# A change to a kernel

A Trainium2 kernel in Tile for eight cores. Each change is traced through the code before it is run; then its result is given, and at the end why.

## The inputs

From the reference program:

~~~python
kernel_name = 'mk_seq_postln_d1_jaxref_r8_45a0e1'
~~~

The reference program's inputs, by name, type and shape, before any split over the cores:

~~~text
L0_attn_x: bfloat16 [2, 1024, 128]
L0_attn_w_qkv: bfloat16 [128, 384]
L0_attn_q_scale: bfloat16 [8]
L0_attn_k_scale: bfloat16 [8]
L0_attn_w_proj: bfloat16 [128, 128]
L0_attn_b_proj: bfloat16 [128]
L0_ffn_w1_w: bfloat16 [512, 128]
L0_ffn_w1_s: bfloat16 [512]
L0_ffn_w2_w: bfloat16 [512, 128]
L0_ffn_w2_s: bfloat16 [512]
L0_ffn_h1_w: bfloat16 [512, 512]
L0_ffn_h1_s: bfloat16 [512]
L0_ffn_h2_w: bfloat16 [512, 512]
L0_ffn_h2_s: bfloat16 [512]
L0_ffn_w3_w: bfloat16 [128, 512]
L0_ffn_w3_s: bfloat16 [128]
~~~

## The kernel

This version passes the check below.

~~~python
from contextlib import ExitStack
import numpy as np
import ml_dtypes
import concourse.bass as bass
from concourse import mybir
from concourse.kernels.custom_comms.operand import get_peer_info
from concourse.libnrt import ArmIdentity
BF = mybir.dt.bfloat16
F32 = mybir.dt.float32
ACT = mybir.ActivationFunctionType
ALU = mybir.AluOpType
ET = mybir.EngineType
N = 1024
C = 128
G8 = [list(range(8))]
SAFE = 15.0
LNEXP = "natural_log_exp_and_others"
def input_shard_spec():
    return {"L0_attn_x": ("core_a", ("core_b", "hbm"), None)}
def _consts():
    bf = ml_dtypes.bfloat16
    p = np.arange(128)
    freqs = 1.0 / 1250 ** (np.arange(4, dtype=np.float32) / 4)
    cols = np.arange(N)
    blk, r = cols // 256, cols % 256
    tok = blk * 256 + 2 * (r % 128) + r // 128
    ang = np.outer(freqs[p % 4], tok.astype(np.float32)).astype(np.float32)
    cos = np.cos(ang)
    sin = np.sin(ang) * np.where((p % 8) < 4, -1.0, 1.0)[:, None]
    rope = np.stack([cos.reshape(128, 4, 256), sin.reshape(128, 4, 256)], axis=2)
    onesbd = np.zeros((128, 4, 32))
    for j in range(4):
        onesbd[:, j, 8 * j:8 * j + 8] = 1
    mask = ((p[:, None] % 32) // 8 == np.arange(4)[None, :]).astype(np.float32)
    second = np.concatenate([onesbd.reshape(128, 128), mask], axis=1)
    return rope.astype(bf), second.astype(bf)
def _route_to_rank0(arm, n, places):
    if not places:
        for k in range(n):
            a = ArmIdentity(k, n=n)
            places[a.node_id_4, a.logical] = a.pa
    rank0 = places[arm.node_id_4, arm.logical - arm.logical % 8]
    return get_peer_info(arm.pa, rank0)
def kernel(tc, ins, outs):
    nc = tc.nc
    x = ins["L0_attn_x"]
    out = outs[0]
    rope_np, second_np = _consts()
    rope_d = nc.inline_tensor(rope_np, "rope_tab")
    second_d = nc.inline_tensor(second_np, "second_tab")
    with (
        tc.tile_pool(name="const", bufs=1) as cp,
        tc.tile_pool(name="work", bufs=2) as wp,
        tc.tile_pool(name="psM", bufs=1, space=bass.MemoryType.PSUM) as psM,
        tc.manual_schedule(engines={ET.PE, ET.Activation, ET.DVE, ET.SP}),
    ):
        qks = [cp.tile([128, 1], BF, name=f"qks{i}") for i in range(2)]
        eps_hi = float(np.float32(8e-6).astype(ml_dtypes.bfloat16))
        epsq = cp.tile([1, 2, 128], BF, name="epsq")
        for i, v in enumerate((eps_hi, 8e-6 - eps_hi)):
            nc.vector.memset(epsq[:, i, :], v)
        ones2 = cp.tile([1, 256], BF, name="ones2")
        nc.vector.memset(ones2[:], 1.0)
        for t in qks:
            nc.vector.memset(t[:], 0.0)
        xown = cp.tile([128, 2, C], BF, name="xown")
        nc.sync.dma_start(out=xown[:], in_=x[0, :, :].rearrange("(p j) f -> p j f", j=2))
        wqkv = cp.tile([128, 384], BF, name="wqkv")
        nc.sync.dma_start(out=wqkv[:], in_=ins["L0_attn_w_qkv"][:, :])
        nc.sync.dma_start(out=qks[0][0:8, :], in_=ins["L0_attn_q_scale"][:].unsqueeze(1))
        nc.scalar.preload_act_table_set(LNEXP)
        grp = nc.scalar.snap(nc.scalar.partition_id() % 4)
        cos, sin = [cp.tile([128, 256], BF, name=f"rope{i}") for i in range(2)]
        rope = [cos[:], sin[:]]
        nc.scalar.dma_start(out=sin[:], in_=rope_d[:, bass.ds(grp, 1), 1, :].squeeze(1))
        nc.scalar.dma_start(out=cos[:], in_=rope_d[:, bass.ds(grp, 1), 0, :].squeeze(1))
        nc.scalar.dma_start(out=qks[1][0:8, :], in_=ins["L0_attn_k_scale"][:].unsqueeze(1))
        second = cp.tile([128, 132], BF, name="second")
        onesbd = second[:, 0:128].rearrange("p (j m) -> p j m", j=4)
        mask = second[:, 128:132]
        identt = cp.tile([128, 128], BF, name="identt")
        ident = identt[:]
        nc.gpsimd.memset(ident.bitcast(mybir.dt.uint32), 0)
        nc.gpsimd.affine_select(out=ident, in_=ident, compare_op=ALU.not_equal, fill=1.0, base=0,
                                pattern=[[-1, 128]], channel_multiplier=1)
        blk1 = cp.tile([128, 16, 8], BF, name="blk1")
        nc.gpsimd.memset(blk1[:], 1.0)
        nc.gpsimd.affine_select(out=blk1[:], in_=blk1[:], compare_op=ALU.is_ge, fill=0.0, base=0,
                                pattern=[[-8, 16], [0, 8]], channel_multiplier=1)
        nc.gpsimd.affine_select(out=blk1[:], in_=blk1[:], compare_op=ALU.is_ge, fill=0.0, base=7,
                                pattern=[[8, 16], [0, 8]], channel_multiplier=-1)
        blockones = blk1[:].rearrange("p b d -> p (b d)")
        sel = cp.tile([128, 2, 16, 8], BF, name="sel")
        nc.gpsimd.tensor_copy(out=sel[:, 0], in_=ident[:, 0:8].unsqueeze(1).broadcast_to([128, 16, 8]))
        for h in range(2):
            src = ident[:, 4 - 4 * h:8 - 4 * h].unsqueeze(1).broadcast_to([128, 16, 4])
            nc.gpsimd.tensor_copy(out=sel[:, 1, :, 4 * h:4 * h + 4], in_=src)
        vbd = cp.tile([128, 8, 544], BF, name="vbd")
        nc.gpsimd.memset(vbd[:, 4:8, :].bitcast(mybir.dt.uint32), 0)
        zero = cp.tile([128, 512], BF, name="zero")
        nc.vector.memset(zero[:], 0.0)
        e0 = float(np.float32((C * 1e-5) ** 0.5 * (1 - 2 ** -8)).astype(ml_dtypes.bfloat16))
        eps_cols = (e0, (C * 1e-5 - e0 * e0) ** 0.5)
        mhalf = cp.tile([128, 1], F32, name="mhalf")
        nc.vector.memset(mhalf[:], -0.5)
        ones1 = cp.tile([128, 128], BF, name="ones1")
        nc.vector.memset(ones1[:], 1.0)
        nc.vector.memset(vbd[:, 0:4, :], 0.0)
        nc.vector.memset(second[:, 0:2], 0.0)
        nc.sync.dma_start(out=second[:], in_=second_d[:, :])
        vpid = nc.vector.partition_id()
        base = vpid // 4 * 4
        slots = [nc.vector.snap(base + (vpid + i) % 4) for i in range(1, 4)]
        def vslot(kt):
            return (vbd[:, kt, :].rearrange("p (j c) -> p j c", j=4)[:, :, 0:128]
                    .rearrange("p j (g m) -> p j g m", m=32)[:, :, :, 0:8])
        def warm(n, tag="pv", cols=512, pw=None):
            pw = psM.tile([128, 512], F32, name="pw", tag=tag) if pw is None else pw
            for i in range(n):
                nc.tensor.matmul(pw[:, 0:cols], lhsT=zero[:, 0:128], rhs=zero[:, 0:cols], start=True, stop=True)
            return pw
        kmine = cp.tile([128, 256], BF, name="kmine")
        vmine = cp.tile([128, 2, 128], BF, name="vmine")
        kev = cp.tile([128, 8, 256], BF, name="kev")
        vev = cp.tile([128, 8, 256], BF, name="vev")
        kT = cp.tile([128, 3, 256], BF, name="kT")
        qbd = cp.tile([128, 4, 256], BF, name="qbd")
        xT = cp.tile([128, 256], BF, name="xT")
        scal = [cp.tile([128, 10], F32, name=f"scal{i}") for i in range(2)]
        psI = [tc.tile_pool(name=f"psI{i}", bufs=1, space=bass.MemoryType.PSUM) for i in range(2)]
        banks = [p.__enter__() for p in psI]
        def bankI(i, nm, cols=256):
            return banks[i].tile([128, cols], F32, name=nm)
        pqr, pmq, pv0 = bankI(0, "pqr"), bankI(0, "pmq"), bankI(0, "pv0", 266)
        pkr, psw, pmk = bankI(1, "pkr"), bankI(1, "psw", 266), bankI(1, "pmk")
        for pm in (pmq, pmk):
            for i in range(2):
                nc.tensor.matmul(pm[:], lhsT=epsq[:, i, :], rhs=ones2[:], start=(i == 0), stop=False)
        warm(1, "pv", 192, warm(1, "pv", 376))
        pt = psM.tile([128, 256], BF, name="pt", tag="m")
        for j in range(2):
            nc.tensor.transpose(pt[:, j * 128:(j + 1) * 128], xown[:, j, :], ident)
        warm(1, "pv", 96, warm(1, "pv", 512))
        nc.vector.tensor_copy(out=xT[:], in_=pt[:])
        wsw = cp.tile([128, 256], BF, name="wsw")
        wv = wqkv[:, 0:256].rearrange("p (h t d) -> p h t d", t=2, d=4)
        wd = wsw[:].rearrange("p (h t d) -> p h t d", t=2, d=4)
        for t in range(2):
            nc.vector.tensor_copy(out=wd[:, :, t, :], in_=wv[:, :, 1 - t, :])
        def scale_columns(i):
            for s in range(2):
                nc.tensor.matmul((pv0, psw)[i][:, 256 + s:257 + s], lhsT=sel[:, s].rearrange("d r e -> d (r e)"),
                                 rhs=qks[i][:], start=True, stop=True)
            nc.tensor.matmul((pv0, psw)[i][:, 258:266], lhsT=qks[i][:].broadcast_to([128, 128]), rhs=ident[:, 0:8],
                             start=True, stop=True)
        def read_scales(i):
            nc.vector.tensor_copy(out=scal[i][:], in_=(pv0, psw)[i][:, 256:266])
        def project(dst, w):
            nc.tensor.matmul(dst[:, 0:256], lhsT=w, rhs=xT[:], start=True, stop=True)
        project(pqr, wqkv[:, 0:128])
        scale_columns(0)
        pswq = psM.tile([128, 256], F32, name="pswq", tag="m")
        project(pswq, wsw[:, 0:128])
        project(pkr, wqkv[:, 128:256])
        project(psw, wsw[:, 128:256])
        def wt(nm, dt=BF):
            return wp.tile([128, 256], dt, name=nm)
        sqk, sqq, t1k, t2k, t1q, t2q = (wt(n) for n in ("sqk", "sqq", "t1k", "t2k", "t1q", "t2q"))
        a1q, uk, uq, rsk, rsq, qn = (wt(n) for n in ("a1q", "uk", "uq", "rsk", "rsq", "qn"))
        lnk, lnq = wt("lnk", F32), wt("lnq", F32)
        full, ha, hb = slice(0, 256), slice(0, 128), slice(128, 256)
        nc.scalar.activation(out=sqq[:], in_=pqr[:], func=ACT.Square)
        read_scales(0)
        nc.scalar.activation(out=a1q[:], in_=pqr[:], func=ACT.Copy, scale=scal[0][:, 0:1])
        nc.scalar.activation(out=sqk[:], in_=pkr[:], func=ACT.Square)
        nc.tensor.matmul(pmq[:], lhsT=blockones, rhs=sqq[:], start=False, stop=True)
        scale_columns(1)
        pw = warm(1, "pv", 352)
        nc.tensor.matmul(pmk[:], lhsT=blockones, rhs=sqk[:], start=False, stop=True)
        def stt(o, a, i, sw, cs):
            nc.vector.scalar_tensor_tensor(out=o[:, cs], in0=a[:, cs], scalar=scal[i][:, sw:sw + 1],
                                           in1=rope[sw][:, cs], op0=ALU.mult, op1=ALU.mult)
        def tt(o, a, b, cs, op=ALU.mult):
            nc.vector.tensor_tensor(out=o[:, cs], in0=a[:, cs], in1=b[:, cs], op=op)
        def rinv(rs, ln, pm, cs):
            nc.scalar.activation(out=ln[:, cs], in_=pm[:, cs], func=ACT.Ln, scale=0.125)
            nc.scalar.activation(out=rs[:, cs], in_=ln[:, cs], func=ACT.Exp, scale=-0.5)
        def spread(j):
            nc.vector.tensor_scalar(out=qbd[:, j, :], in0=qn[:], scalar1=mask[:, j:j + 1], scalar2=None, op0=ALU.mult)
        rinv(rsq, lnq, pmq, full)
        rinv(rsk, lnk, pmk, ha)
        stt(t2q, pswq, 0, 1, full)
        nc.vector.tensor_tensor(out=t1q[:], in0=a1q[:], in1=cos[:], op=ALU.mult)
        read_scales(1)
        warm(1, pw=pw)
        for j in range(2):
            nc.tensor.matmul(pv0[:, j * 128:(j + 1) * 128], lhsT=xT[:, j * 128:(j + 1) * 128],
                             rhs=wqkv[:, 256:384], start=True, stop=True)
        warm(4, pw=pw)
        nc.scalar.activation(out=vmine[:].rearrange("p j f -> p (j f)"), in_=pv0[:, 0:256], func=ACT.Copy)
        rinv(rsk, lnk, pmk, hb)
        qsqr = cp.tile([1, 2, 2, 4], F32, name="qsqr")
        for i in range(2):
            row = scal[i][0:1, 2:10].rearrange("o (h d) -> o h d", h=2)
            nc.gpsimd.tensor_tensor(out=qsqr[:, i], in0=row, in1=row, op=ALU.mult)
        qpr = cp.tile([1, 2, 2, 4], F32, name="qpr")
        nc.gpsimd.tensor_tensor(out=qpr[:], in0=qsqr[:, 0].unsqueeze(2).broadcast_to([1, 2, 2, 4]),
                                in1=qsqr[:, 1].unsqueeze(1).broadcast_to([1, 2, 2, 4]), op=ALU.mult)
        bound = cp.tile([1, 1], F32, name="bound")
        tt(uq, t1q, t2q, full, ALU.add)
        stt(t2k, psw, 1, 1, ha)
        stt(t1k, pkr, 1, 0, ha)
        tt(qn, uq, rsq, full)
        nc.vector.tensor_reduce(out=bound[:], in_=qpr[:], axis=mybir.AxisListType.XYZ, op=ALU.max)
        nc.gpsimd.tensor_tensor(out=uk[:, ha], in0=t1k[:, ha], in1=t2k[:, ha], op=ALU.add)
        spread(0)
        spread(1)
        tt(kmine, uk, rsk, ha)
        stt(t2k, psw, 1, 1, hb)
        stt(t1k, pkr, 1, 0, hb)
        spread(2)
        tt(uk, t1k, t2k, hb, ALU.add)
        spread(3)
        tt(kmine, uk, rsk, hb)
        for kt in range(2):
            nc.vector.tensor_copy(out=vslot(kt), in_=vmine[:, kt, :].rearrange("p (g j m) -> p j g m", g=4, j=4))
        for p in reversed(psI):
            p.__exit__(None, None, None)
        with tc.collective(replica_groups=G8, shared_outs=[vev[:], kev[:]], sems=2) as cc:
            cc.remote_dma_broadcast_einops(vev[:], vmine[:].rearrange("p j f -> p (j f)"), remote_sem=cc.sems[0],
                                           repeat="R p f -> S p R f")
            cc.remote_dma_broadcast_einops(kev[:], kmine[:], remote_sem=cc.sems[1], repeat="R p f -> S p R f")
            cc.wait_inc(cc.sems[0], 16, acquire=[vev[:]])
            cc.wait_inc(cc.sems[1], 16, acquire=[kev[:]])
        def load(shape, nm, src, eng=nc.sync):
            t = cp.tile(shape, BF, name=nm)
            eng.dma_start(out=t[:], in_=src)
            return t
        wproj = load([128, C], "wproj", ins["L0_attn_w_proj"][:, :])
        bproj = load([1, C], "bproj", ins["L0_attn_b_proj"][None, :])
        w12 = cp.tile([128, 2, 4, 128], BF, name="w12")
        hh = cp.tile([128, 2, 4, 512], BF, name="hh")
        sraw = cp.tile([128, 4, 4], BF, name="sraw")
        for i, nm in enumerate(("w1", "w2", "h1", "h2")):
            nc.sync.dma_start(out=sraw[:, i, :], in_=ins["L0_ffn_" + nm + "_s"][:].rearrange("(p a) -> p a", a=4))
        s3 = load([128, 1], "s3", ins["L0_ffn_w3_s"][:].unsqueeze(1))
        for i, nm in enumerate(("w1", "w2")):
            nc.sync.dma_start(out=w12[:, i], in_=ins["L0_ffn_" + nm + "_w"][:, :].rearrange("(p a) i -> p a i", a=4))
        nc.vector.memset(hh[:, 0, 0, 0:1], 0.0)
        for i, nm in enumerate(("h1", "h2")):
            nc.sync.dma_start(out=hh[:, i], in_=ins["L0_ffn_" + nm + "_w"][:, :].rearrange("(p a) i -> p a i", a=4))
        w3 = cp.tile([128, 512], BF, name="w3")
        for h in range(2):
            nc.sync.dma_start(out=w3[:, 256 * h:256 * h + 256], in_=ins["L0_ffn_w3_w"][:, 256 * h:256 * h + 256])
        def attend(slow):
            stack = ExitStack()
            ap_ = stack.enter_context(tc.tile_pool(name="aconst", bufs=1))
            aw = stack.enter_context(tc.tile_pool(name="awork", bufs=2))
            app = stack.enter_context(tc.tile_pool(name="apbuf", bufs=4))
            psS_cm = [tc.tile_pool(name=f"psS{i}", bufs=1, space=bass.MemoryType.PSUM) for i in range(2)]
            psS = [p.__enter__() for p in psS_cm]
            gath = []
            for b in range(2):
                t = ap_.tile([128, 3 + b, 256], BF, name=f"gath{b}")
                nc.gpsimd.memset(t[:].bitcast(mybir.dt.uint32), 0)
                gath.append(t)
            sf = ap_.tile([128, 4, 4], F32, name="sf")
            s3f = ap_.tile([128, 1], F32, name="s3f")
            w12s = ap_.tile([128, 2, 4, 128], BF, name="w12s")
            hs = ap_.tile([128, 2, 4, 512], BF, name="hs")
            w3s = ap_.tile([128, 512], BF, name="w3s")
            w12T = ap_.tile([128, 2, 4, 128], BF, name="w12T")
            hT = ap_.tile([128, 2, 4, 4, 128], BF, name="hT")
            w3T = ap_.tile([128, 4, 128], BF, name="w3T")
            wprojc = ap_.tile([128, 1, 128], BF, name="wprojc")
            bprojc = ap_.tile([128, 1, 130], BF, name="bprojc")
            epsrow = ap_.tile([128, 130], BF, name="epsrow")
            identc = ap_.tile([128, 128], BF, name="identc")
            def wtrans(srcs, dst):
                ptw = psM.tile([128, 1024], BF, name="ptw", tag="m")
                for i, s in enumerate(srcs):
                    nc.tensor.transpose(ptw[:, i * 128:(i + 1) * 128], s, ident)
                nc.vector.tensor_copy(out=dst, in_=ptw[:, 0:128 * len(srcs)])
            def scale_cols(dst, src, s):
                nc.vector.tensor_scalar(out=dst, in0=src, scalar1=s, scalar2=None, op0=ALU.mult)
            def kv_block(i):
                nc.vector.tensor_copy(out=kT[:, i, :], in_=kev[:, bass.ds(slots[i], 1), :].squeeze(1))
                for j in range(2):
                    src = vev[:, bass.ds(slots[i], 1), j * 128:(j + 1) * 128].squeeze(1)
                    nc.vector.tensor_copy(out=vslot(2 * i + 2 + j), in_=src.rearrange("p (g j m) -> p j g m", g=4, j=4))
            def f_scales():
                nc.vector.tensor_copy(out=sf[:], in_=sraw[:])
                nc.vector.tensor_copy(out=s3f[:], in_=s3[:])
                for i in range(2):
                    for a in range(4):
                        scale_cols(w12s[:, i, a, :], w12[:, i, a, :], sf[:, i, a:a + 1])
            def f_w12():
                wtrans([w12s[:, i, a, :] for i in range(2) for a in range(4)],
                       w12T[:].rearrange("p i a m -> p (i a m)"))
            def f_hs(i):
                def f():
                    for a in range(4):
                        scale_cols(hs[:, i, a, :], hh[:, i, a, :], sf[:, 2 + i, a:a + 1])
                return f
            def f_h(i, b):
                def f():
                    wtrans([hs[:, i, a, ib::4] for ib in (2 * b, 2 * b + 1) for a in range(4)],
                           hT[:, i, 2 * b:2 * b + 2].rearrange("p b a m -> p (b a m)"))
                return f
            def centre(dst, src, n, nm):
                parts = dst.shape[0]
                sm = ap_.tile([parts, n], F32, name=nm + "s")
                mn = ap_.tile([parts, n], F32, name=nm + "m")
                nc.vector.tensor_reduce(out=sm[:], in_=src, axis=mybir.AxisListType.X, op=ALU.add)
                nc.vector.tensor_scalar(out=mn[:], in0=sm[:], scalar1=1.0 / C, scalar2=None, op0=ALU.mult)
                for i in range(n):
                    nc.vector.tensor_scalar(out=dst[:, i, :], in0=src[:, i, :], scalar1=mn[:, i:i + 1], scalar2=None,
                                            op0=ALU.subtract)
            def f_w3s():
                scale_cols(w3s[:], w3[:], s3f[:])
            def f_w3():
                ptw = psM.tile([128, 4, 128], BF, name="ptw3", tag="m")
                for ib in range(4):
                    nc.tensor.transpose(ptw[:, ib, :], w3s[:, ib::4], ident)
                centre(w3T[:], ptw[:], 4, "cw")
            def f_proj():
                centre(wprojc[:], wproj[:].unsqueeze(1), 1, "cp")
                nc.vector.memset(bprojc[:], 0.0)
                centre(bprojc[0:1, :, 0:128], bproj[:].unsqueeze(1), 1, "cb")
                nc.vector.memset(epsrow[:], 0.0)
                for i, e in enumerate(eps_cols):
                    for t in (bprojc[0:1, 0, 128 + i:129 + i], epsrow[0:1, 128 + i:129 + i]):
                        nc.vector.memset(t, e)
                    nc.vector.memset(bprojc[0:1, :, 128 + i:129 + i], e)
                nc.vector.tensor_scalar(out=identc[:], in0=ident, scalar1=1.0 / C, scalar2=None, op0=ALU.subtract)
            fill = {0: [lambda: warm(3, "m")], 1: [lambda: warm(2, "m")], 2: [lambda: kv_block(0), lambda: kv_block(1), lambda: kv_block(2)],
                    4: [f_scales], 5: [f_w12], 6: [f_hs(0)], 7: [f_h(0, 0)], 9: [f_h(0, 1)], 10: [f_hs(1)],
                    11: [f_h(1, 0)], 13: [f_h(1, 1)], 14: [f_w3s], 15: [f_w3], 16: [f_proj]}
            pv = psM.tile([128, 512], F32, name="pvt", tag="pv")
            pvn, pvd = pv[:, 0:256], pv[:, 256:512]
            pvt = [pvn, pvd]
            units = [(kt, hh_, g) for kt in range(8) for hh_ in range(2) for g in range(4)]
            groups = [units[u:u + 3] for u in range(0, 64, 3)]
            NG = len(groups)
            seen = [0] * 4
            def keys(kt, g):
                if kt < 2:
                    return kmine[32 * g:32 * g + 32, kt * 128:(kt + 1) * 128]
                return kT[32 * g:32 * g + 32, (kt - 2) // 2, (kt % 2) * 128:(kt % 2 + 1) * 128]
            if slow:
                sel4 = ap_.tile([128, 4, 128], BF, name="sel4")
                nc.gpsimd.memset(sel4[:], 0.0)
                for g in range(4):
                    nc.gpsimd.affine_select(out=sel4[:], in_=sel4[:], compare_op=ALU.not_equal, fill=1.0,
                                            base=-32 * g, pattern=[[-1, 4], [0, 128]], channel_multiplier=1)
                neg = ap_.tile([128, 2, 128], BF, name="neg")
                nc.vector.memset(neg[:], 0.0)
                negT = ap_.tile([128, 256], BF, name="negT")
                for i in range(3):
                    kv_block(i)
                for h in range(16):
                    g, j = h // 4, h % 4
                    rows = slice(32 * g, 32 * g + 32)
                    for a in range(2):
                        pM = psS[a].tile([128, 3, 512], F32, name="pM", tag="S")
                        for b in range(4):
                            kb = kmine[rows, :] if b == 0 else kT[rows, b - 1, :]
                            nc.tensor.matmul(pM[:, b // 2, (b % 2) * 256:(b % 2 + 1) * 256],
                                             lhsT=qbd[rows, j, a * 128:(a + 1) * 128], rhs=kb, start=True, stop=True)
                        nc.vector.tensor_reduce(out=neg[:, a, 32 * g + j:32 * g + j + 1],
                                                in_=pM[:, 0:2, :], axis=mybir.AxisListType.XY, op=ALU.max)
                for a in range(2):
                    pN = psM.tile([128, 128], BF, name="pN", tag="m")
                    nc.tensor.transpose(pN[:], neg[:, a, :], ident)
                    nc.vector.tensor_scalar(out=negT[:, a * 128:(a + 1) * 128], in0=pN[:], scalar1=-1.0, scalar2=None,
                                            op0=ALU.mult)
                fill.pop(2)
            def scores(gi):
                pS = psS[gi % 2].tile([128, 3, 512], F32, name="pS", tag="S")
                for i, (kt, h2_, g) in enumerate(groups[gi]):
                    rows = slice(32 * g, 32 * g + 32)
                    if not slow:
                        nc.tensor.matmul(pS[:, i, :], lhsT=keys(kt, g), rhs=qbd[rows, 2 * h2_:2 * h2_ + 2, :],
                                         start=True, stop=True)
                    for j in (2 * h2_, 2 * h2_ + 1) if slow else ():
                        part = pS[:, i, (j % 2) * 256:(j % 2 + 1) * 256]
                        nc.tensor.matmul(part, lhsT=keys(kt, g), rhs=qbd[rows, j, :], start=True, stop=False)
                        nc.tensor.matmul(part, lhsT=sel4[rows, j, :], rhs=negT[rows, :], start=False, stop=True)
                return pS
            def exps(gi, pS):
                n = len(groups[gi])
                if n > 1:
                    P = app.tile([128, 3, 512], BF, name="P")
                    nc.scalar.activation(out=P[:, 0:n, :], in_=pS[:, 0:n, :], func=ACT.Exp, scale=float(8 ** -0.5))
                    return [P[:, :, jj * 256:(jj + 1) * 256] for jj in range(2)]
                halves = [app.tile([128, 1, 256], BF, name=f"Pl{jj}") for jj in range(2)]
                for jj in range(2):
                    nc.scalar.activation(out=halves[jj][:, 0, :], in_=pS[:, 0, jj * 256:(jj + 1) * 256], func=ACT.Exp,
                                         scale=float(8 ** -0.5))
                return [t[:] for t in halves]
            def values(gi, P):
                for jj, which in ((0, 1), (0, 0), (1, 1), (1, 0)):
                    for i, (kt, h2_, g) in enumerate(groups[gi]):
                        j = 2 * h2_ + jj
                        lhsT = vbd[:, kt, 128 * j + 32 * g:128 * j + 32 * g + 32] if which == 0 else onesbd[:, j, :]
                        nc.tensor.matmul(
                            pvt[which][32 * g:32 * g + 32, :], lhsT=lhsT, rhs=P[jj][:, i, :],
                            start=(seen[g] == 0), stop=(seen[g] == 63), skip_group_check=True)
                        seen[g] += 1
            pS = scores(0)
            prev = None
            for gi in range(NG):
                P = exps(gi, pS)
                if gi + 1 < NG:
                    pS = scores(gi + 1)
                if prev is not None:
                    values(gi - 1, prev)
                prev = P
                for f in fill.get(gi, ()):
                    f()
            values(NG - 1, prev)
            for p in reversed(psS_cm):
                p.__exit__(None, None, None)
            psT_cm = tc.tile_pool(name="psT", bufs=6, space=bass.MemoryType.PSUM)
            psT = psT_cm.__enter__()
            def bank(cols=512):
                return psT.tile([128, cols], F32, name="pT", tag="T")
            def half(a):
                return slice(a * 128, (a + 1) * 128)
            lnd = aw.tile([128, 256], F32, name="lnd")
            rden = aw.tile([128, 256], F32, name="rden")
            aT = aw.tile([128, 256], BF, name="aT")
            py = [bank(130) for _ in range(2)]
            for a in range(2):
                nc.tensor.matmul(py[a][:, 0:128], lhsT=xT[:, half(a)], rhs=identc[:], start=True, stop=False,
                                 skip_group_check=True)
                nc.tensor.matmul(py[a][:], lhsT=ones1[:], rhs=bprojc[:, 0, :], start=False, stop=False,
                                 skip_group_check=True)
            warm(1, "m")
            for a in range(2):
                nc.scalar.activation(out=lnd[:, half(a)], in_=pvd[:, half(a)], func=ACT.Ln,
                                     scale=2.0 ** -10)
            for a in range(2):
                nc.scalar.activation(out=rden[:, half(a)], in_=lnd[:, half(a)], func=ACT.Exp, scale=-1.0)
            for a in range(2):
                nc.vector.scalar_tensor_tensor(out=aT[:, half(a)], in0=pvn[:, half(a)], scalar=2.0 ** -10,
                                               in1=rden[:, half(a)], op0=ALU.mult, op1=ALU.mult)
                nc.tensor.matmul(py[a][:, 0:128], lhsT=aT[:, half(a)], rhs=wprojc[:, 0, :], start=False, stop=True,
                                 skip_group_check=True)
            def meansq(ps, dst):
                junk = aw.tile([128, 130], BF, name="junk")
                nc.scalar.activation(out=junk[:], in_=ps[:], func=ACT.Square, scale=float(C ** -0.5), accum_out=dst)
            def inverse_root(ps):
                v = aw.tile([128, 1], F32, name="v", bufs=4)
                meansq(ps, v[:])
                r = aw.tile([128, 1], F32, name="r", bufs=4)
                nc.gpsimd.tensor_tensor(out=r[:], in0=v[:], in1=mhalf[:], op=ALU.pow)
                return r
            def copied(ps):
                t = aw.tile([128, 128], F32, name="c", bufs=4)
                nc.vector.tensor_copy(out=t[:], in_=ps[:, 0:128])
                return t
            r = [inverse_root(py[a]) for a in range(2)]
            nc.scalar.preload_act_table_set("silu_and_others")
            c = [copied(py[a]) for a in range(2)]
            x1 = [aw.tile([128, 128], BF, name=f"x1{h}") for h in range(2)]
            x1T = [aw.tile([128, 128], BF, name=f"x1T{h}") for h in range(2)]
            pz = [psM.tile([128, 130], F32, name=f"pz{h}", tag=t) for h, t in enumerate(("m", "pv"))]
            def eps(h):
                nc.tensor.matmul(pz[h][:], lhsT=ones1[:], rhs=epsrow[:], start=True, stop=False, skip_group_check=True)
            def residual(h, stop):
                nc.tensor.matmul(pz[h][:, 0:128], lhsT=x1T[h][:], rhs=identc[:], start=False, stop=stop,
                                 skip_group_check=True)
            def apply(h):
                nc.vector.tensor_scalar(out=x1[h][:], in0=c[h][:], scalar1=r[h][:], scalar2=None, op0=ALU.mult)
            def turn(h):
                pt1 = psT.tile([128, 128], BF, name="pt1", tag="T")
                nc.tensor.transpose(pt1[:], x1[h][:], ident)
                return pt1
            def turned(h, pt1):
                nc.vector.tensor_copy(out=x1T[h][:], in_=pt1[:])
            def pairs(nm):
                return [[aw.tile([128, 2, 128], BF, name=f"{nm}{h}{q}") for q in range(2)] for h in range(2)]
            h0 = [[aw.tile([128, 128], BF, name=f"h00{k}") for k in range(2)] + [aw.tile([128, 2, 128], BF, name="h002")],
                  [aw.tile([128, 2, 128], BF, name=f"h01{q}") for q in range(2)]]
            h1, h2 = pairs("h1"), pairs("h2")
            chunks = {0: [[h0[0][0][:], h0[0][1][:], h0[0][2][:, 0, :], h0[0][2][:, 1, :]],
                          [h0[1][k // 2][:, k % 2, :] for k in range(4)]],
                      1: [[h1[h][k // 2][:, k % 2, :] for k in range(4)] for h in range(2)]}
            def first(dst, h, i, k):
                nc.tensor.matmul(dst, lhsT=w12T[:, i, k, :], rhs=x1T[h][:], start=True, stop=True)
            def gate(src):
                gt = aw.tile(list(src.shape), BF, name="gt", bufs=4)
                nc.scalar.activation(out=gt[:], in_=src, func=ACT.Silu)
                return gt
            def product(dst, src, gt):
                nc.vector.tensor_tensor(out=dst, in0=src, in1=gt, op=ALU.mult)
            pw = warm(4, "m")
            apply(0)
            pt0 = turn(0)
            for h in range(2):
                eps(h)
            apply(1)
            pt1 = turn(1)
            turned(0, pt0)
            turned(1, pt1)
            def pair(t):
                return t.rearrange("p (k i t) -> p k i t", k=2, i=2)
            for k in range(2):
                pf = bank(256)
                for i in range(2):
                    first(pf[:, half(i)], 0, i, k)
                product(chunks[0][0][k], pf[:, half(1)], gate(pf[:, half(0)])[:])
            pf = bank()
            for k in range(2):
                for i in range(2):
                    first(pair(pf[:])[:, k, i, :], 0, i, 2 + k)
            gt = gate(pair(pf[:])[:, :, 0, :])
            product(h0[0][2][:], pair(pf[:])[:, :, 1, :], gt[:])
            pf = [bank() for _ in range(2)]
            for i in range(2):
                for k in range(4):
                    first(pf[i][:, 128 * k:128 * k + 128], 1, i, k)
            gt = gate(pf[0][:])
            for q in range(2):
                cs = slice(256 * q, 256 * q + 256)
                product(h0[1][q][:].rearrange("p c t -> p (c t)"), pf[1][:, cs], gt[:, cs])
            nc.scalar.preload_act_table_set("gelu_and_others")
            order = [(i, a) for i in (0, 1) for a in range(4)] + [(i, a) for q in (0, 1) for a in (2 * q, 2 * q + 1)
                                                                  for i in (2, 3)]
            def layer(li, ho):
                for h in range(2):
                    ph = [bank(256) for _ in range(2)]
                    left = [8, 8]
                    for i, a in order:
                        q = a // 2
                        nc.tensor.matmul(ph[q][:, half(a % 2)], lhsT=hT[:, li, i, a, :], rhs=chunks[li][h][i],
                                         start=(left[q] == 8), stop=(left[q] == 1), skip_group_check=True)
                        left[q] -= 1
                    for q in range(2):
                        nc.scalar.activation(out=ho[h][q][:].rearrange("p c t -> p (c t)"), in_=ph[q][:], func=ACT.Gelu)
            layer(0, h1)
            layer(1, h2)
            def last(h, i, stop):
                nc.tensor.matmul(pz[h][:, 0:128], lhsT=h2[h][i // 2][:, i % 2, :], rhs=w3T[:, i, :], start=False,
                                 stop=stop, skip_group_check=True)
            for i in range(4):
                last(0, i, False)
            residual(0, True)
            residual(1, False)
            for i in range(4):
                last(1, i, i == 3)
            y = ap_.tile([128, 256], BF, name="y")
            r, c = [], []
            for h in range(2):
                r.append(inverse_root(pz[h]))
                c.append(copied(pz[h]))
            for h in range(2):
                nc.vector.tensor_scalar(out=y[:, half(h)], in0=c[h][:], scalar1=r[h][:], scalar2=None, op0=ALU.mult)
            psT_cm.__exit__(None, None, None)
            nc.sync.dma_start(out=out[0, 0:256, :].rearrange("(p j) f -> p (j f)", j=2), in_=y[:])
            with tc.collective(replica_groups=G8, shared_outs=[t[:] for t in gath], sems=2) as cc:
                places = {}
                for arm in tc.SwitchCoreId([ET.Pool], n=128):
                    to = _route_to_rank0(arm, 128, places)
                    r = arm.logical % 8
                    if r > 0:
                        slot = r - 1 if r < 4 else r - 4
                        for cs in (half(0), half(1)):
                            cc.remote_dma(gath[r // 4][:, slot, cs], y[:, cs], remote_sem=cc.sems[r // 4],
                                          pid=to.peer_pid, routing_id=to.peer_routing_id,
                                          dma_engine_mask=to.peer_dma_mask)
                    else:
                        cc.wait_entry_barrier(synchronizes=[t[:] for t in gath])
                    for b in range(2 if r == 0 else 0):
                        peers = [places[arm.node_id_4, arm.logical + i] for i in range(max(1, 4 * b), 4 * b + 4)]
                        total = 2 * sum(get_peer_info(src, arm.pa).peer_dma_mask.bit_count() for src in peers)
                        cc.wait_inc(cc.sems[b], total, acquire=[gath[b][:]])
            for arm in tc.SwitchCoreId([ET.SP], n=128):
                for b in range(2 if arm.logical % 8 == 0 else 0):
                    nc.sync.dma_start(out=out[b, 256 - 256 * b:, :].rearrange("(r p j) f -> p r (j f)", p=128, j=2),
                                      in_=gath[b][:])
            stack.close()
        bits = nc.values_load(bound[:].bitcast(mybir.dt.int32))
        with tc.If(bits <= int(np.float32(SAFE * SAFE).view(np.int32)), preferred_fallthrough_block=True) as cmp:
            attend(False)
        with cmp.Else():
            attend(True)
~~~

## The check

Each version is built for the chip and then run in the instruction-level simulator with its race detector on. The run must end, and the outputs must be finite and agree with the reference within bounds. A version can fail by a data race, a semaphore race, a deadlock, NaN or inf, wrong values, a read of memory that it has not written, or a refusal by the build. The simulator fills memory that was never written with NaN and refuses most reads of bytes that still belong to an earlier tile. Tile gives a tile its slot at its first write; tiles of one tag take their slots in the order in which the code first writes them, while other ready work may be reordered; a deadlock over slots is found when the kernel is built.

## Change 1, to the kernel above

~~~diff
--- before.py
+++ after.py
@@ -226,6 +226,12 @@
             nc.vector.tensor_copy(out=vslot(kt), in_=vmine[:, kt, :].rearrange("p (g j m) -> p j g m", g=4, j=4))
         for p in reversed(psI):
             p.__exit__(None, None, None)
+        psS_cm = [tc.tile_pool(name=f"psS{i}", bufs=1, space=bass.MemoryType.PSUM) for i in range(2)]
+        psS = [p.__enter__() for p in psS_cm]
+        scored = [psS[a].tile([128, 3, 512], F32, name=f"pS{a}") for a in range(2)]
+        for g in range(3):
+            rows = slice(32 * g, 32 * g + 32)
+            nc.tensor.matmul(scored[0][:, g, :], lhsT=kmine[rows, 0:128], rhs=qbd[rows, 0:2, :], start=True, stop=True)
         with tc.collective(replica_groups=G8, shared_outs=[vev[:], kev[:]], sems=2) as cc:
             cc.remote_dma_broadcast_einops(vev[:], vmine[:].rearrange("p j f -> p (j f)"), remote_sem=cc.sems[0],
                                            repeat="R p f -> S p R f")
@@ -257,8 +263,6 @@
             ap_ = stack.enter_context(tc.tile_pool(name="aconst", bufs=1))
             aw = stack.enter_context(tc.tile_pool(name="awork", bufs=2))
             app = stack.enter_context(tc.tile_pool(name="apbuf", bufs=4))
-            psS_cm = [tc.tile_pool(name=f"psS{i}", bufs=1, space=bass.MemoryType.PSUM) for i in range(2)]
-            psS = [p.__enter__() for p in psS_cm]
             gath = []
             for b in range(2):
                 t = ap_.tile([128, 3 + b, 256], BF, name=f"gath{b}")
@@ -362,7 +366,7 @@
                     g, j = h // 4, h % 4
                     rows = slice(32 * g, 32 * g + 32)
                     for a in range(2):
-                        pM = psS[a].tile([128, 3, 512], F32, name="pM", tag="S")
+                        pM = scored[a]
                         for b in range(4):
                             kb = kmine[rows, :] if b == 0 else kT[rows, b - 1, :]
                             nc.tensor.matmul(pM[:, b // 2, (b % 2) * 256:(b % 2 + 1) * 256],
@@ -376,7 +380,7 @@
                                             op0=ALU.mult)
                 fill.pop(2)
             def scores(gi):
-                pS = psS[gi % 2].tile([128, 3, 512], F32, name="pS", tag="S")
+                pS = scored[gi % 2]
                 for i, (kt, h2_, g) in enumerate(groups[gi]):
                     rows = slice(32 * g, 32 * g + 32)
                     if not slow:
@@ -407,7 +411,7 @@
                             pvt[which][32 * g:32 * g + 32, :], lhsT=lhsT, rhs=P[jj][:, i, :],
                             start=(seen[g] == 0), stop=(seen[g] == 63), skip_group_check=True)
                         seen[g] += 1
-            pS = scores(0)
+            pS = scores(0) if slow else scored[0]
             prev = None
             for gi in range(NG):
                 P = exps(gi, pS)
@@ -419,12 +423,11 @@
                 for f in fill.get(gi, ()):
                     f()
             values(NG - 1, prev)
-            for p in reversed(psS_cm):
-                p.__exit__(None, None, None)
-            psT_cm = tc.tile_pool(name="psT", bufs=6, space=bass.MemoryType.PSUM)
-            psT = psT_cm.__enter__()
+            taken = []
             def bank(cols=512):
-                return psT.tile([128, cols], F32, name="pT", tag="T")
+                n = len(taken) % 6
+                taken.append(n)
+                return scored[n // 3][:, n % 3, 0:cols]
             def half(a):
                 return slice(a * 128, (a + 1) * 128)
             lnd = aw.tile([128, 256], F32, name="lnd")
@@ -474,11 +477,11 @@
             def apply(h):
                 nc.vector.tensor_scalar(out=x1[h][:], in0=c[h][:], scalar1=r[h][:], scalar2=None, op0=ALU.mult)
             def turn(h):
-                pt1 = psT.tile([128, 128], BF, name="pt1", tag="T")
-                nc.tensor.transpose(pt1[:], x1[h][:], ident)
+                pt1 = bank(64).bitcast(BF)
+                nc.tensor.transpose(pt1, x1[h][:], ident)
                 return pt1
             def turned(h, pt1):
-                nc.vector.tensor_copy(out=x1T[h][:], in_=pt1[:])
+                nc.vector.tensor_copy(out=x1T[h][:], in_=pt1)
             def pairs(nm):
                 return [[aw.tile([128, 2, 128], BF, name=f"{nm}{h}{q}") for q in range(2)] for h in range(2)]
             h0 = [[aw.tile([128, 128], BF, name=f"h00{k}") for k in range(2)] + [aw.tile([128, 2, 128], BF, name="h002")],
@@ -557,7 +560,6 @@
                 c.append(copied(pz[h]))
             for h in range(2):
                 nc.vector.tensor_scalar(out=y[:, half(h)], in0=c[h][:], scalar1=r[h][:], scalar2=None, op0=ALU.mult)
-            psT_cm.__exit__(None, None, None)
             nc.sync.dma_start(out=out[0, 0:256, :].rearrange("(p j) f -> p (j f)", j=2), in_=y[:])
             with tc.collective(replica_groups=G8, shared_outs=[t[:] for t in gath], sems=2) as cc:
                 places = {}
@@ -586,3 +588,5 @@
             attend(False)
         with cmp.Else():
             attend(True)
+        for p in reversed(psS_cm):
+            p.__exit__(None, None, None)
~~~

### Trace

1. The hunks, in order.
 - After the `psI` exits: the two `psS` pools open early. `scored[0]` and `scored[1]` are each [128,3,512] F32, three banks. Three matmuls fill `scored[0]` from `kmine` and `qbd`.
 - `attend`: its own `psS` pools go.
 - Slow path: `pM = scored[a]`.
 - `scores`: `pS = scored[gi % 2]`.
 - Start of the loop: `scores(0) if slow else scored[0]`.
 - End of the loop: the `psS` exit and the `psT` pool go; `bank` rotates through six banks of `scored`.
 - `turn`/`turned`: a 64-column bank slice bitcast to BF replaces a `psT` tile.
 - The `psT` exit goes; the `psS` exits move behind the Else.

2. PSUM space. `psM` has tags "pv" and "m" with one slot each, at most 2 KiB per partition (`ptw` is 1024 × 2 B), so 2 banks. `scored` takes 2 × 3 × 2 KiB, 6 banks. The six `psI` banks have been closed by `p.__exit__` just before, and `psT` no longer opens. The sum is 8 of 8, and each index 0..2 of a `scored` tile is one whole bank.

3. Does the early matmul compute group 0? `units` starts (0,0,0),(0,0,1),(0,0,2). `keys(0, g)` is `kmine[32g:32g+32, 0:128]`, and the rhs in `scores` is `qbd[rows, 0:2, :]`. The added lines use exactly these, into bank g. `kmine` is written in full by the two `tt(kmine, uk, rsk, ...)`, and `qbd` 0 and 1 by `spread(0)` and `spread(1)`, all earlier in the code. `exps(0)` reads `pS[:, 0:3, :]`, 3 × 512 columns, all written.

4. Loop trips on the fast path. gi=0: `exps` reads `scored[0]`, then `scores(1)` writes `scored[1]`. gi=1: `exps(1)` reads `scored[1]`, `scores(2)` overwrites `scored[0]`, after `exps(0)` in the code, and Tile tracks that write after read. gi=20 uses `scored[0]`; gi=21 has one unit, so it writes bank 0 of `scored[1]` and `exps` reads only `pS[:, 0, ...]`. Every wait points to earlier code, so PE and ACT form no cycle.

5. Is `scored[1]` a problem because its first write lies inside the If and the Else writes it too? `kT` is also a tile from an outer pool, written only by `kv_block` inside each branch, so the builder accepts such a tile. In the Else the ordering against the old `psI1` readers needs a look, should the slot wait be attached in the If only. The readers of `pkr`, `psw` and `pmk` feed `t1k`, `t2k`, `rsk` and `sqk`; all lead into `kmine`, on which the early PE matmul already waits. `read_scales(1)` on `psw` feeds `stt` through `scal[1]`. The old reads are finished before PE gets there.

6. Slow path: `pM` for h=0 writes banks 0 and 1 of `scored[0]` from row tile 0, while the early matmul wrote bank 1 from row tile 1 with no read between. The Trainium skill's PSUM page says that different row tiles must not hit one bank at the same time, and that software must order them. The first bank-1 writer is b=2, with rhs `kT[rows, 1, :]`. That copy comes from `kev`, whose broadcast sends `kmine`; the copy needs not wait for the early matmuls, so no line orders the two formally. PE issues the early ones first, and a gather and the branch lie between. The branch is chosen by `bits <= ...SAFE*SAFE`; the input generator's scale values are not printed. An ordinary scale near 1 gives a bound near 1 against 225, and then this code does not run.

7. Row tiles on the fast path. `scores(2)` has units (0,1,2),(0,1,3),(1,0,0): bank 0 moves from row tile 0 to 2. `exps(0)` read all three banks between, and the write waits for that read. The same holds for every later reuse, and for `py` after `exps(20)`.

8. The rotation of `bank`: `py` 0,1; `turn` 2,3; the `pf` pairs 4,5; the third `pf` 0; `pf` list 1,2; layer 0: 3,4 then 5,0; layer 1: 1,2 then 3,4. Last readers: `py` by `inverse_root` and `copied`, before the `pf` on 0; bank 2 by `turned(0, pt0)` before the list; bank 3 by `turned(1, pt1)` before layer 0; 4 and 5 by `product`; 0 by its `gate` and `product`; the list on 1 and 2 by its `gate` and `product`, before layer 1; layer banks by Gelu. Each read precedes the reuse in the code, so no value is lost and in-order issue does not lock.

9. Do ACT and DVE now collide? `meansq` (ACT) and `copied` (DVE) read the same `py` bank. Tile serializes two engines on one bank within a tensor, and both accesses are now within one tensor, `scored[0]`.

10. Accumulation. `py[a]` starts with 128 columns, `start=True`, then adds 130 columns with `start=False`. The Trainium skill's PSUM page states that the first matmul clears the bits of the whole 2 KiB bank, so columns 128 and 129, holding old scores, are overwritten. `meansq` reads 130 written columns. `ph` has two 128-column parts per bank with `start` once per bank: the second part finds clear bits and overwrites, then adds. Two `py` tiles lie in different banks.

11. The transpose. `bank(64)` is [128,64] F32, 256 B, and the bitcast gives [128,128] BF: unit step, even length, word-aligned start, as that page asks of 2-byte transposes. Its output dtype matches `x1` in BF. `turned` reads BF from PSUM, which DVE may do. The bitcast widens the count; the kernel elsewhere only narrows it or keeps it, so the builder's support is a small open point.

12. Names. `pf[:]`, `pair(pf[:])`, `py[a][:, 0:128]` and `src.shape` now act on access patterns, which slice alike. No `psT` remains, and `psS` is only iterated. `stack.close()` ends inside each branch, before the outer `psS` exits, so nesting is kept.

13. Weighed: the one unordered pair lies on the slow path in step 6, probably not executed, and apart in time even there. The riskiest new access on the executed path is `py` over old scores in `scored[0]`; the tracked read by `exps(20)` and the `start=True` clear close it. The forecast is a pass, with the widening bitcast and the tile shared across both branches as the remaining doubts.

Verdict before the run: it passes the check (chance of passing: 80 in 100).

### Result

The version passed the check.

## Why change 1 passed

A near version deadlocked:

~~~text
concourse.bass_interp.DeadlockException: Deadlock detected!
Tile pS_351 (needed by I-352, InstMatmult from kernel.py::389) is waiting for a slot of tag 'S' of pool 'psS0' (bufs=1); all of that tag's slots are held by pS_273.
If the tiles on a line above must be live at the same time, raise bufs= for their tag or give some of them another tag.
Core 0, ins I-353, InstMatmult from kernel.py::389 deadlocked waiting for instruction I-352, InstMatmult from kernel.py::389 to start in instruction I-353
Core 0, ins I-354, InstMatmult from kernel.py::389 deadlocked waiting for instruction I-352, InstMatmult from kernel.py::389 to start in instruction I-354
[cut]
~~~

From that version to this one:

~~~diff
--- before.py
+++ after.py
@@ -229,10 +229,8 @@
         psS_cm = [tc.tile_pool(name=f"psS{i}", bufs=1, space=bass.MemoryType.PSUM) for i in range(2)]
         psS = [p.__enter__() for p in psS_cm]
-        def score_bank(a):
-            return psS[a].tile([128, 3, 512], F32, name="pS", tag="S")
-        pS0 = score_bank(0)
+        scored = [psS[a].tile([128, 3, 512], F32, name=f"pS{a}") for a in range(2)]
         for g in range(3):
             rows = slice(32 * g, 32 * g + 32)
-            nc.tensor.matmul(pS0[:, g, :], lhsT=kmine[rows, 0:128], rhs=qbd[rows, 0:2, :], start=True, stop=True)
+            nc.tensor.matmul(scored[0][:, g, :], lhsT=kmine[rows, 0:128], rhs=qbd[rows, 0:2, :], start=True, stop=True)
         with tc.collective(replica_groups=G8, shared_outs=[vev[:], kev[:]], sems=2) as cc:
             cc.remote_dma_broadcast_einops(vev[:], vmine[:].rearrange("p j f -> p (j f)"), remote_sem=cc.sems[0],
@@ -369,5 +367,5 @@
                     rows = slice(32 * g, 32 * g + 32)
                     for a in range(2):
-                        pM = score_bank(a)
+                        pM = scored[a]
                         for b in range(4):
                             kb = kmine[rows, :] if b == 0 else kT[rows, b - 1, :]
@@ -383,5 +381,5 @@
                 fill.pop(2)
             def scores(gi):
-                pS = score_bank(gi % 2)
+                pS = scored[gi % 2]
                 for i, (kt, h2_, g) in enumerate(groups[gi]):
                     rows = slice(32 * g, 32 * g + 32)
@@ -414,5 +412,5 @@
                             start=(seen[g] == 0), stop=(seen[g] == 63), skip_group_check=True)
                         seen[g] += 1
-            pS = scores(0) if slow else pS0
+            pS = scores(0) if slow else scored[0]
             prev = None
             for gi in range(NG):
@@ -426,10 +424,9 @@
                     f()
             values(NG - 1, prev)
-            six = [score_bank(a) for a in range(2)]
             taken = []
             def bank(cols=512):
                 n = len(taken) % 6
                 taken.append(n)
-                return six[n // 3][:, n % 3, 0:cols]
+                return scored[n // 3][:, n % 3, 0:cols]
             def half(a):
                 return slice(a * 128, (a + 1) * 128)
~~~

The change could most easily have broken at the slots of the two score pools. The early matmuls write group 0's scores into three of the pools' six banks before `tc.If`, and both branches then need all six.

The line that keeps this right is `scored = [psS[a].tile([128, 3, 512], F32, name=f"pS{a}") for a in range(2)]`. It makes one tile per pool, and `scores`, `pM` and `bank` all reuse it. No later write asks for a second slot: `scored[0]` keeps its own, and `scored[1]` takes the only slot of its pool, still unused, at its first write inside the branch. Ordinary read and write dependencies then order the reuse.

The near version called `score_bank` each time, for a new tile of tag 'S' in a pool with `bufs=1`. Its message says pS_351 waits for the psS0 slot held by pS_273. Likely pS_273 is `pS0`, written before the If, and pS_351 is the tile of `scores(2)`, the first new psS0 tile on the fast path.

The rule that one slot admits one live tile comes from the message. Likely `pS0`, opened outside the If and read inside it by `exps(0)`, is released only after the conditional. The tile wanting its slot lies inside, so neither can proceed. The original kernel also made a new 'S' tile per group, but opened pools and tiles inside the branch, where each was released after its `exps`.

The trace in hindsight. The forecast was right. Steps 4 and 5 decided it: reuse of `scored` waits only on earlier code, and an outer tile may be written in both branches. The trace never states the slot rule that the near version broke.

Step 5 is false in "all lead into `kmine`, on which the early PE matmul already waits": that matmul reads only `kmine[rows, 0:128]`, so the readers of the `hb` half need not precede it. In the Else, `kb = kmine[rows, :]` reads all 256 columns before `scored[1]` is written. Step 12 is false in "`psS` is only iterated": the line that makes `scored` indexes it as `psS[a]`, and it is `psS_cm` that is iterated; nothing turns on this.

The pass settles the widening bitcast and the shared tile for the builder. The bank-1 row-tile pair of step 6 remains in the passing version. Whether the slow path was executed is not printed, so that pair counts as not run, and nothing about the chip is settled.

To carry over. When work is moved ahead of a Tile If, check whether code inside the If asks for a new tile of the same tag while the early tile holds the only slot; reusing the early tile itself avoids that request.
